# A change to a kernel

A Trainium2 kernel in raw Bass. Each change is traced through the code before it is run; then its result is given, and at the end why.

## The inputs

From the reference program:

~~~python
kernel_name = 'mk_dlrm_tower_d1_rec_r8_a2a0cf'
~~~

The reference program's inputs, by name, type and shape:

~~~text
dense_ctx: float32 [2048, 16]
ids: int32 [2048, 32]
tbl_0: float32 [12500, 16]
tbl_1: float32 [1250, 16]
tbl_2: float32 [125000, 16]
tbl_3: float32 [1000, 16]
tbl_4: float32 [1000, 16]
tbl_5: float32 [1250, 16]
tbl_6: float32 [125000, 16]
tbl_7: float32 [1250, 16]
tbl_8: float32 [12500, 16]
tbl_9: float32 [1000, 16]
tbl_10: float32 [125000, 16]
tbl_11: float32 [1250, 16]
tbl_12: float32 [125000, 16]
tbl_13: float32 [125000, 16]
tbl_14: float32 [1000, 16]
tbl_15: float32 [1250, 16]
tbl_16: float32 [125000, 16]
tbl_17: float32 [1250, 16]
tbl_18: float32 [125000, 16]
tbl_19: float32 [125000, 16]
tbl_20: float32 [125000, 16]
tbl_21: float32 [1000, 16]
tbl_22: float32 [125000, 16]
tbl_23: float32 [1250, 16]
tbl_24: float32 [125000, 16]
tbl_25: float32 [12500, 16]
tbl_26: float32 [1250, 16]
tbl_27: float32 [1000, 16]
tbl_28: float32 [1000, 16]
tbl_29: float32 [1000, 16]
tbl_30: float32 [1000, 16]
tbl_31: float32 [1250, 16]
W_top1: float32 [208, 512]
b_top1: float32 [512]
W_top2: float32 [512, 256]
b_top2: float32 [256]
W_top3: float32 [256, 1]
L0_rec_W0: float32 [32, 32, 64]
L0_rec_W1: float32 [32, 64, 64]
L0_rec_W2: float32 [32, 64, 64]
~~~

## The kernel

This version passes the check below.

~~~python
from contextlib import ExitStack
import concourse.bass as bass
from concourse import mybir
F32 = mybir.dt.float32
BF16 = mybir.dt.bfloat16
I32 = mybir.dt.int32
ALU = mybir.AluOpType
ACT = mybir.ActivationFunctionType
AX = mybir.AxisListType
P = 128
B, M, D, H = 2048, 32, 16, 64
G = B // P
N = 512
DC = N // P
CHUNKS = D // DC
PAIRS = CHUNKS // 2
MQ = M // 4
HH = H // 32
KT = MQ * HH
ZU = 4
BLOCKS = KT // ZU
ZS = 2 * BLOCKS
T0 = 4
XS = 4
LG = 2 * PAIRS
BY_POOL = {(s, BLOCKS - 1, 1) for s in range(3)}
ZPG = LG * ZS - len(BY_POOL)
UPG = LG * BLOCKS
XPG = LG * 2 * HH
ROWS = 2 * M
SQ = M // 2
PARTS = 3
STACK = [(0, 0), (1, 0), (2, 0), (0, 1), (1, 1), (0, 2)]
F1, F2 = 512, 256
DMA = 16
ACC0, ACC1, ACC2 = (0, 1), (2, 0), (1, 2)
def build(nc, dense_t, ids, tables, w0_a, w0_b, w0_squares, w1, w2, wt1, bt1, wt2, bt2, wt3, out):
    x0_dram = nc.dram_tensor("x0_scratch", [ROWS, CHUNKS, N], F32, kind="Internal").ap()
    sq_dram = nc.dram_tensor("squares_scratch", [PARTS, SQ, CHUNKS, N], BF16, kind="Internal").ap()
    ctx = ExitStack()
    with ctx:
        def sb(name, shape, dt=F32):
            return ctx.enter_context(nc.sbuf_tensor(name, shape, dt))
        def sem(name):
            return ctx.enter_context(nc.semaphore(name))
        ident = sb("ident", [P, P])
        idx = sb("idx", [P, M], I32)
        looked_up = sb("looked_up", [P, M * D])
        x0_t = sb("x0_t", [P, N])
        sq_rest = sb("sq_rest", [SQ * CHUNKS, N])
        sq_parts = sb("sq_parts", [SQ * CHUNKS, PARTS, N], BF16)
        x0_b = sb("x0_b", [P, PAIRS, MQ, 2, N])
        xk_pool = sb("xk_pool", [P, N])
        l0_rep = sb("l0_rep", [P, 2, N])
        l0_z = sb("l0_z", [P, PAIRS, T0, 2, N])
        l0_sq = sb("l0_sq", [len(STACK) * SQ, PAIRS, 2, N], BF16)
        z = sb("z", [P, ZS, ZU, N])
        w0_s = sb("w0_s", [P, T0, H])
        w0_t = z[:, 0, 0, 0:T0 * H].rearrange("p (t k) -> p t k", t=T0)
        w_sq = sb("w_sq", [len(STACK) * SQ, H], BF16)
        w_sq_rest = sb("w_sq_rest", [len(STACK) * SQ, H])
        w_sq_parts = sb("w_sq_parts", [len(STACK) * SQ, PARTS, H], BF16)
        w_cin = sb("w_cin", [P, 2, KT, H])
        wt1_s = sb("wt1_s", [P, 2, F1])
        wt2_s = sb("wt2_s", [P, F1 // P, F2])
        wt3_s = sb("wt3_s", [P, F2 // P])
        bt1_s = sb("bt1_s", [P, F1 // P])
        bt2_s = sb("bt2_s", [P, F2 // P])
        zsum = sb("zsum", [P, DC * P])
        zvec = sb("zvec", [P, 3, P])
        zcross = sb("zcross", [P, 2, P])
        mlp_in = sb("mlp_in", [P, 2, P])
        mlp_zvec = [(0, 0, 0), (1, 64, 0), (2, 0, 1)]
        dense_s = mlp_in[H:H + D, 1]
        h1 = sb("h1", [P, F1 // P, P])
        h2 = sb("h2", [P, F2 // P, P])
        y_s = sb("y_s", [1, P])
        acc = ctx.enter_context(nc.psum_tensor("acc", [P, 3, N], F32))
        xk = ctx.enter_context(nc.psum_tensor("xk", [P, XS, N], F32))
        stage = ctx.enter_context(nc.psum_tensor("stage", [P, N], F32))
        weights_loaded = sem("weights_loaded")
        ident_zero = sem("ident_zero")
        ident_ready = sem("ident_ready")
        w0_ready = sem("w0_ready")
        idx_loaded = sem("idx_loaded")
        rows_looked_up = sem("rows_looked_up")
        x0_transposed = sem("x0_transposed")
        x0_in_sbuf = sem("x0_in_sbuf")
        x0_stored = sem("x0_stored")
        sq_first = sem("sq_first")
        sq_second = sem("sq_second")
        sq_left = sem("sq_left")
        sq_third = sem("sq_third")
        sq_stored = sem("sq_stored")
        sq_loaded = [sem(f"sq_loaded{p}") for p in range(PAIRS)]
        w_sq_steps = sem("w_sq_steps")
        w_sq_loaded = sem("w_sq_loaded")
        z0_loaded = [sem(f"z0_loaded{p}") for p in range(PAIRS)]
        rep_loaded = sem("rep_loaded")
        x0b_loaded = [sem(f"x0b_loaded{p}") for p in range(PAIRS)]
        l0_products = sem("l0_products")
        l0_done = sem("l0_done")
        xk_ready = sem("xk_ready")
        xk_pool_ready = sem("xk_pool_ready")
        z_by_pool = sem("z_by_pool")
        z_ready = sem("z_ready")
        z_used = sem("z_used")
        acc0_taken = sem("acc0_taken")
        acc1_taken = sem("acc1_taken")
        zvec_ready = sem("zvec_ready")
        zcross_ready = sem("zcross_ready")
        mlp_in_ready = sem("mlp_in_ready")
        dense_loaded = sem("dense_loaded")
        h1_done = sem("h1_done")
        h1_ready = sem("h1_ready")
        h2_done = sem("h2_done")
        h2_ready = sem("h2_ready")
        y_done = sem("y_done")
        y_ready = sem("y_ready")
        out_stored = sem("out_stored")
        steps_of_sync = sem("steps_of_sync")
        steps_of_pool = sem("steps_of_pool")
        weight_loads = [
            (w0_s, w0_a), (w0_t, w0_b), (w_sq_rest, w0_squares), (w_cin[:, 0], w1), (w_cin[:, 1], w2), (wt1_s[:, 0], wt1[0:P]),
            (wt2_s, wt2), (wt3_s, wt3), (bt1_s, bt1), (bt2_s, bt2),
        ]
        WEIGHTS = DMA * (len(weight_loads) + 1)
        Z0_LOADS = 6
        REP_LOADS = 4
        X0B_LOADS = 4
        def made(s, j, c):
            at = (s, j, c)
            return sum(b <= at and b not in BY_POOL for b in
                       [(i, k, e) for i in range(LG) for k in range(BLOCKS) for e in range(2)])
        def by_pool(s):
            return sum(b[0] <= s for b in BY_POOL)
        block = ctx.enter_context(nc.Block())
        @block.sync
        def _(sp):
            def load_idx(g):
                sp.dma_start(idx[:], ids[bass.ds(g, 1)].rearrange("g r m -> (g r) m")).then_inc(idx_loaded, DMA)
            def store_x0():
                for first in (0, M):
                    dst = x0_dram[first:first + M].rearrange("m c n -> (m c) n")
                    sp.dma_start(dst, x0_t[:]).then_inc(x0_stored, DMA)
            def store_squares():
                sp.dma_start(sq_dram.rearrange("p m c n -> (m c) p n"), sq_parts[:]).then_inc(sq_stored, DMA)
            def load_squares():
                for p in range(PAIRS):
                    for w in range(PARTS):
                        first, count = STACK.index((0, w)), PARTS - w
                        src = sq_dram[0:count, :, 2 * p:2 * p + 2].rearrange("p m c n -> (p m) c n")
                        dst = l0_sq[SQ * first:SQ * (first + count), p]
                        sp.dma_start(dst, src).then_inc(sq_loaded[p], DMA)
            def load_z0(pair):
                rows = x0_dram[:, 2 * pair:2 * pair + 2]
                row = CHUNKS * N
                for j in range(4):
                    shifted = rows[j + 1:j + 1 + M]
                    tiles = T0 if j < 3 else T0 - 1
                    src = bass.AP(shifted.tensor, shifted.offset, [[row, M], [4 * row, tiles], [1, 2 * N]])
                    dst = l0_z[32 * j:32 * j + 32, pair, 0:tiles].rearrange("p t c n -> p t (c n)")
                    sp.dma_start(dst, src).then_inc(z0_loaded[pair], DMA)
                for first in (96, 96 + SQ):
                    sp.dma_start(l0_z[first:first + SQ, pair, T0 - 1], rows[SQ:M]).then_inc(z0_loaded[pair], DMA)
            def load_rep(pair):
                for j in range(4):
                    sp.dma_start(l0_rep[32 * j:32 * j + 32], x0_dram[0:M, 2 * pair:2 * pair + 2]).then_inc(rep_loaded, DMA)
            def load_x0b(pair):
                for j in range(4):
                    first = x0_dram[j:j + 1, 2 * pair:2 * pair + 2]
                    src = bass.AP(first.tensor, first.offset, [[0, 32], [4 * CHUNKS * N, MQ], [1, 2 * N]])
                    dst = x0_b[32 * j:32 * j + 32, pair].rearrange("p m c n -> p m (c n)")
                    sp.dma_start(dst, src).then_inc(x0b_loaded[pair], DMA)
            def load_dense(g):
                sp.dma_start(dense_s, dense_t[bass.ds(g, 1)].rearrange("g d r -> (g d) r")).then_inc(dense_loaded, DMA)
            def iteration(g, front, lookup, mlp):
                def wait(semaphore, value):
                    sp.wait_ge(semaphore, value)
                    sp.sem_inc(steps_of_sync, 1)
                def dense():
                    if mlp:
                        wait(h1_done, g)
                    load_dense(g)
                if not front:
                    dense()
                    return
                wait(rep_loaded, 2 * REP_LOADS * DMA * (g + 1))
                for p in range(PAIRS):
                    wait(z0_loaded[p], Z0_LOADS * DMA * (g + 1))
                    wait(x0b_loaded[p], X0B_LOADS * DMA * (g + 1))
                wait(x0_in_sbuf, g + 2)
                store_x0()
                wait(x0_stored, 2 * DMA * (g + 2))
                wait(l0_done, 2 * g + 1)
                load_rep(0)
                load_z0(0)
                wait(l0_done, 2 * g + 2)
                load_z0(1)
                wait(sq_third, g + 2)
                for p in range(PAIRS):
                    wait(sq_loaded[p], PARTS * DMA * (g + 1))
                store_squares()
                wait(sq_stored, DMA * (g + 2))
                load_squares()
                wait(l0_products, 4 * g + 6)
                load_rep(1)
                dense()
                for p in range(PAIRS):
                    wait(z_ready, ZPG * g + made(2 + p, BLOCKS - 1, 1))
                    if (2 + p, BLOCKS - 1, 1) in BY_POOL:
                        wait(z_by_pool, len(BY_POOL) * g + by_pool(2 + p))
                    load_x0b(p)
                if lookup is not None:
                    wait(rows_looked_up, M * DMA * (g + 3))
                    if lookup:
                        load_idx(g + 3)
            load_idx(0)
            for dst, src in weight_loads:
                sp.dma_start(dst[:], src).then_inc(weights_loaded, DMA)
            sp.dma_start(wt1_s[0:H + D, 1], wt1[P:]).then_inc(weights_loaded, DMA)
            sp.wait_ge(rows_looked_up, M * DMA)
            load_idx(1)
            sp.wait_ge(w_sq_steps, 4)
            for w in range(PARTS):
                rows = slice(SQ * STACK.index((0, w)), SQ * (STACK.index((0, w)) + PARTS - w))
                sp.dma_start(w_sq[rows], w_sq_parts[rows, w]).then_inc(w_sq_loaded, DMA)
            sp.wait_ge(x0_in_sbuf, 1)
            store_x0()
            sp.wait_ge(x0_stored, 2 * DMA)
            load_rep(0)
            load_z0(0)
            sp.wait_ge(sq_third, 1)
            store_squares()
            load_x0b(0)
            sp.wait_ge(sq_stored, DMA)
            load_squares()
            load_z0(1)
            sp.wait_ge(l0_products, 2)
            load_rep(1)
            load_x0b(1)
            sp.wait_ge(rows_looked_up, 2 * M * DMA)
            load_idx(2)
            iteration(0, True, True, False)
            with sp.Fori(1, G - 3) as g:
                iteration(g, True, True, True)
            iteration(G - 3, True, False, True)
            iteration(G - 2, True, None, True)
            iteration(G - 1, False, None, True)
        @block.gpsimd
        def _(pool):
            def look_up(fields):
                for m in fields:
                    pool.indirect_dma_start(
                        out=looked_up[:, m * D:(m + 1) * D], out_offset=None, in_=tables[m],
                        in_offset=bass.IndirectOffsetOnAxis(ap=idx[:, m:m + 1], axis=0),
                    ).then_inc(rows_looked_up, DMA)
            def products(g, pair):
                pool.wait_ge(rep_loaded, REP_LOADS * DMA * (2 * g + pair + 1))
                pool.wait_ge(z0_loaded[pair], Z0_LOADS * DMA * (g + 1))
                for c in range(2):
                    nc.gpsimd.tensor_tensor(
                        l0_z[:, pair, :, c], l0_z[:, pair, :, c], l0_rep[:, c].unsqueeze(1).to_broadcast([P, T0, N]), ALU.mult,
                    ).then_inc(l0_products, 1)
            def cin_block(g, s, fresh=False):
                j, pair = BLOCKS - 1, s % PAIRS
                pool.wait_ge(x0b_loaded[pair], X0B_LOADS * DMA * (g + 1))
                pool.wait_ge(xk_pool_ready, len(BY_POOL) * g + by_pool(s))
                if not (fresh and s == 0):
                    pool.wait_ge(z_used, UPG * g + BLOCKS * s)
                nc.gpsimd.tensor_tensor(
                    z[:, 2 * j + 1], x0_b[:, pair, MQ - ZU:MQ, 1],
                    xk_pool[:].unsqueeze(1).to_broadcast([P, ZU, N]), ALU.mult,
                ).then_inc(z_by_pool, 1)
            def iteration(g, front, lookup, fresh=False):
                quarter = M // 4
                cin_block(g, 0, fresh)
                if lookup:
                    pool.wait_ge(idx_loaded, DMA * (g + 3))
                    pool.wait_ge(x0_transposed, g + 2)
                    pool.sem_inc(steps_of_pool, 1)
                    look_up(range(0, 2 * quarter))
                cin_block(g, 1)
                if front:
                    products(g + 1, 0)
                cin_block(g, 2)
                if lookup:
                    look_up(range(2 * quarter, 3 * quarter))
                if front:
                    products(g + 1, 1)
                if lookup:
                    look_up(range(3 * quarter, M))
            nc.gpsimd.memset(ident[:], 0.0).then_inc(ident_zero, 1)
            pool.wait_ge(ident_zero, 1)
            nc.gpsimd.affine_select(
                out=ident[:], in_=ident[:], compare_op=ALU.not_equal, fill=1.0, base=0,
                pattern=[[-1, P]], channel_multiplier=1,
            ).then_inc(ident_ready, 1)
            pool.wait_ge(idx_loaded, DMA)
            look_up(range(M))
            pool.wait_ge(x0_transposed, 1)
            pool.wait_ge(idx_loaded, 2 * DMA)
            look_up(range(M))
            iteration(0, True, True, fresh=True)
            with pool.Fori(1, G - 2) as g:
                iteration(g, True, True)
            iteration(G - 2, True, False)
            iteration(G - 1, False, False)
        @block.tensor
        def _(pe):
            def transposes(g):
                pe.wait_ge(rows_looked_up, M * DMA * (g + 1))
                by_coord = looked_up[:].rearrange("p (mc q) -> p q mc", q=DC)
                for q in range(DC):
                    last = nc.tensor.transpose(stage[:, q * P:(q + 1) * P], by_coord[:, q], ident[:])
                last.then_inc(x0_transposed, 1)
            def layer0(g, pair):
                to = acc[:, ACC0[pair]]
                pe.wait_ge(l0_products, 4 * g + 2 * pair + 2)
                for t in range(T0):
                    for c in range(2):
                        nc.tensor.matmul(
                            to[64 * c:64 * c + H], w0_s[:, t], l0_z[:, pair, t, c], start=(t == 0), stop=False)
                pe.wait_ge(sq_loaded[pair], PARTS * DMA * (g + 1))
                for c in range(2):
                    last = nc.tensor.matmul(
                        to[64 * c:64 * c + H], w_sq[:], l0_sq[:, pair, c], start=False, stop=True)
                last.then_inc(l0_done, 1)
            def contract(g, s):
                layer, pair = 1 + s // PAIRS, s % PAIRS
                to = acc[:, (ACC0, ACC1, ACC2)[layer][pair]]
                for j in range(BLOCKS):
                    pe.wait_ge(z_ready, ZPG * g + made(s, j, 1))
                    if (s, j, 1) in BY_POOL:
                        pe.wait_ge(z_by_pool, len(BY_POOL) * g + by_pool(s))
                    for u in range(ZU):
                        k = j * ZU + u
                        for c in range(2):
                            last = nc.tensor.matmul(
                                to[64 * c:64 * c + H], w_cin[:, layer - 1, k], z[:, 2 * j + c, u],
                                start=(k == 0), stop=(k == KT - 1),
                            )
                    last.then_inc(z_used, 1)
            def mlp1(g, staged):
                pe.wait_ge(mlp_in_ready, g + 1)
                pe.wait_ge(dense_loaded, DMA * (g + 1))
                pe.wait_ge(x0_in_sbuf, staged)
                pe.wait_ge(sq_first, staged)
                for i in range(F1 // P):
                    cols = slice(i * P, (i + 1) * P)
                    nc.tensor.matmul(stage[:, cols], wt1_s[:, 0, cols], mlp_in[:, 0], start=True, stop=False)
                    last = nc.tensor.matmul(
                        stage[:, cols], wt1_s[0:H + D, 1, cols], mlp_in[0:H + D, 1], start=False, stop=True)
                last.then_inc(h1_done, 1)
            def mlp2(g):
                pe.wait_ge(h1_ready, g + 1)
                for i in range(F2 // P):
                    cols = slice(i * P, (i + 1) * P)
                    for k in range(F1 // P):
                        last = nc.tensor.matmul(stage[:, cols], wt2_s[:, k, cols], h1[:, k], start=(k == 0), stop=(k == F1 // P - 1))
                last.then_inc(h2_done, 1)
            def mlp3(g):
                pe.wait_ge(h2_ready, g + 1)
                for k in range(F2 // P):
                    last = nc.tensor.matmul(stage[0:1, 0:P], wt3_s[:, k:k + 1], h2[:, k], start=(k == 0), stop=(k == F2 // P - 1))
                last.then_inc(y_done, 1)
            def iteration(g, front, mlp):
                if not (isinstance(g, int) and g < 2):
                    pe.wait_ge(y_ready, g - 1)
                if front and mlp:
                    transposes(g + 1)
                if mlp:
                    pe.wait_ge(acc1_taken, 3 * g)
                contract(g, 0)
                if front and not mlp:
                    transposes(g + 1)
                pe.wait_ge(xk_ready, XPG * g + 4)
                pe.wait_ge(acc0_taken, 3 * g + 1)
                contract(g, 1)
                if mlp:
                    mlp1(g - 1, g + 2 if front else G)
                pe.wait_ge(xk_ready, XPG * g + 8)
                pe.wait_ge(acc1_taken, 3 * g + 1)
                contract(g, 2)
                if mlp:
                    mlp2(g - 1)
                if front:
                    pe.wait_ge(xk_ready, XPG * g + 16)
                    pe.wait_ge(acc1_taken, 3 * g + 2)
                    layer0(g + 1, 0)
                pe.wait_ge(xk_ready, XPG * g + 12)
                pe.wait_ge(acc0_taken, 3 * g + 2)
                contract(g, 3)
                if mlp:
                    mlp3(g - 1)
                if front:
                    pe.wait_ge(acc0_taken, 3 * g + 3)
                    layer0(g + 1, 1)
            pe.wait_ge(ident_ready, 1)
            transposes(0)
            pe.wait_ge(w0_ready, 2)
            pe.wait_ge(w_sq_loaded, PARTS * DMA)
            pe.wait_ge(weights_loaded, WEIGHTS)
            layer0(0, 0)
            layer0(0, 1)
            iteration(0, True, False)
            with pe.Fori(1, G - 1) as g:
                iteration(g, True, True)
            iteration(G - 1, False, True)
            pe.wait_ge(y_ready, G - 1)
            mlp1(G - 1, G)
            mlp2(G - 1)
            mlp3(G - 1)
        @block.scalar
        def _(act):
            def x0_out(g):
                act.wait_ge(x0_transposed, g + 1)
                if not (isinstance(g, int) and g == 0):
                    act.wait_ge(x0_stored, 2 * DMA * g)
                    act.wait_ge(sq_stored, DMA * g)
                nc.scalar.activation(x0_t[:], stage[:], ACT.Copy).then_inc(x0_in_sbuf, 1)
                some = stage[0:SQ * CHUNKS]
                nc.scalar.activation(sq_rest[:], some, ACT.Square)
                nc.scalar.activation(sq_parts[:, 0], some, ACT.Square).then_inc(sq_first, 1)
            def second_part(g):
                act.wait_ge(sq_left, g + 1)
                nc.scalar.activation(sq_parts[:, 1], sq_rest[:], ACT.Copy).then_inc(sq_second, 1)
            def xk_tiles(g, s, bank, wait_source, first=False):
                wait_source()
                for h in range(HH):
                    for c in range(2):
                        slot = 2 * h + c
                        if not first:
                            act.wait_ge(z_ready, ZPG * g + made(s - 1, 2 * h + 1, c))
                        src = acc[64 * c + 32 * h:64 * c + 32 * h + 32, bank]
                        for q in range(4):
                            last = nc.scalar.activation(xk[32 * q:32 * q + 32, slot], src, ACT.Relu)
                        last.then_inc(xk_ready, 1)
                        if (s % LG, BLOCKS - 1, c) in BY_POOL and h == HH - 1:
                            if not first:
                                act.wait_ge(z_by_pool, len(BY_POOL) * g + by_pool(s - 1))
                            for q in range(4):
                                last = nc.scalar.activation(xk_pool[32 * q:32 * q + 32], src, ACT.Relu)
                            last.then_inc(xk_pool_ready, 1)
            def after_layer0(g, pair):
                return lambda: act.wait_ge(l0_done, 2 * g + pair + 1)
            def after_step(g, s):
                return lambda: act.wait_ge(z_used, UPG * g + BLOCKS * (s + 1))
            def take(g, layer):
                if not (isinstance(g, int) and g == 0 and layer == 0):
                    act.wait_ge(zvec_ready, 3 * g + layer)
                nc.scalar.activation(zsum[:], acc[:, (ACC0, ACC1, ACC2)[layer][0]], ACT.Relu).then_inc(acc0_taken, 1)
            def cross(g):
                act.wait_ge(zvec_ready, 3 * g + 3)
                if not (isinstance(g, int) and g == 0):
                    act.wait_ge(mlp_in_ready, g)
                for layer, first, tile in mlp_zvec:
                    other = H - first
                    last = nc.scalar.activation(zcross[first:first + H, tile], zvec[other:other + H, layer], ACT.Copy)
                last.then_inc(zcross_ready, 1)
            def h1_out(g):
                act.wait_ge(h1_done, g + 1)
                if not (isinstance(g, int) and g == 0):
                    act.wait_ge(h2_done, g)
                for i in range(F1 // P):
                    last = nc.scalar.activation(h1[:, i], stage[:, i * P:(i + 1) * P], ACT.Relu, bias=bt1_s[:, i:i + 1])
                last.then_inc(h1_ready, 1)
            def h2_out(g):
                act.wait_ge(h2_done, g + 1)
                if not (isinstance(g, int) and g == 0):
                    act.wait_ge(y_done, g)
                for i in range(F2 // P):
                    last = nc.scalar.activation(h2[:, i], stage[:, i * P:(i + 1) * P], ACT.Relu, bias=bt2_s[:, i:i + 1])
                last.then_inc(h2_ready, 1)
            def y_out(g):
                act.wait_ge(y_done, g + 1)
                if not (isinstance(g, int) and g == 0):
                    act.wait_ge(out_stored, DMA * g)
                nc.scalar.activation(y_s[:], stage[0:1, 0:P], ACT.Copy).then_inc(y_ready, 1)
                act.wait_ge(y_ready, g + 1)
                act.dma_start(out[bass.ds(g, 1)].rearrange("g r one -> (g one) r"), y_s[:]).then_inc(out_stored, DMA)
            def iteration(g, front, mlp):
                if front and mlp:
                    x0_out(g + 1)
                xk_tiles(g, 1, ACC0[1], after_layer0(g, 1))
                if front and not mlp:
                    x0_out(g + 1)
                take(g, 0)
                if mlp:
                    cross(g - 1)
                if front:
                    second_part(g + 1)
                xk_tiles(g, 2, ACC1[0], after_step(g, 0))
                take(g, 1)
                xk_tiles(g, 3, ACC1[1], after_step(g, 1))
                if mlp:
                    h1_out(g - 1)
                if front:
                    xk_tiles(g, 4, ACC0[0], after_layer0(g + 1, 0))
                act.wait_ge(z_used, UPG * g + 3 * BLOCKS)
                take(g, 2)
                if mlp:
                    h2_out(g - 1)
                    y_out(g - 1)
            x0_out(0)
            second_part(0)
            act.wait_ge(weights_loaded, WEIGHTS)
            xk_tiles(0, 0, ACC0[0], after_layer0(0, 0), first=True)
            iteration(0, True, False)
            iteration(1, True, True)
            with act.Fori(2, G - 1) as g:
                iteration(g, True, True)
            iteration(G - 1, False, True)
            cross(G - 1)
            h1_out(G - 1)
            h2_out(G - 1)
            y_out(G - 1)
            act.wait_ge(out_stored, DMA * G)
        @block.vector
        def _(dve):
            def products(g, s, j, c, fresh):
                if (s, j, c) in BY_POOL:
                    return
                pair, h, m0 = s % PAIRS, (j * ZU) // MQ, (j * ZU) % MQ
                if s < PAIRS and j == 0:
                    dve.wait_ge(x0b_loaded[pair], X0B_LOADS * DMA * (g + 1))
                if j % (BLOCKS // HH) == 0:
                    dve.wait_ge(xk_ready, XPG * g + 2 * HH * s + 2 * h + c + 1)
                if c == 0 and not (fresh and s == 0):
                    dve.wait_ge(z_used, UPG * g + BLOCKS * (s - 1) + j + 1)
                nc.vector.tensor_tensor(
                    z[:, 2 * j + c], x0_b[:, pair, m0:m0 + ZU, c],
                    xk[:, 2 * h + c].unsqueeze(1).to_broadcast([P, ZU, N]), ALU.mult,
                ).then_inc(z_ready, 1)
            def add_up(g, layer):
                dve.wait_ge(acc0_taken, 3 * g + layer + 1)
                nc.vector.scalar_tensor_tensor(
                    zsum[:], acc[:, (ACC0, ACC1, ACC2)[layer][1]], 0.0, zsum[:], ALU.max, ALU.add,
                ).then_inc(acc1_taken, 1)
            def add_coordinates(g, layer):
                dve.wait_ge(acc1_taken, 3 * g + layer + 1)
                nc.vector.tensor_reduce(
                    zvec[:, layer], zsum[:].rearrange("p (c r) -> p r c", c=DC), AX.X, ALU.add,
                ).then_inc(zvec_ready, 1)
            def add_chunks(g):
                dve.wait_ge(zcross_ready, g + 1)
                if not (isinstance(g, int) and g == 0):
                    dve.wait_ge(h1_done, g)
                for layer, first, tile in mlp_zvec:
                    rows = slice(first, first + H)
                    last = nc.vector.tensor_tensor(mlp_in[rows, tile], zvec[rows, layer], zcross[rows, tile], ALU.add)
                last.then_inc(mlp_in_ready, 1)
            def what_is_left(g):
                dve.wait_ge(sq_first, g + 1)
                nc.vector.tensor_tensor(sq_rest[:], sq_rest[:], sq_parts[:, 0], ALU.subtract).then_inc(sq_left, 1)
            def third_part(g):
                dve.wait_ge(sq_second, g + 1)
                nc.vector.tensor_tensor(sq_parts[:, 2], sq_rest[:], sq_parts[:, 1], ALU.subtract).then_inc(sq_third, 1)
            def finish(g):
                dve.wait_ge(z_used, UPG * (g + 1))
                add_up(g, 2)
                add_coordinates(g, 2)
            def iteration(g, fresh=False, front=True):
                for s in range(LG):
                    for j in range(BLOCKS):
                        for c in range(2):
                            products(g, s, j, c, fresh)
                        if (s, j) == (0, 1) and not fresh:
                            finish(g - 1)
                        if (s, j) == (0 if not fresh else 1, 3) and front:
                            what_is_left(g + 1)
                        if (s, j) == (1, 1):
                            dve.wait_ge(xk_ready, XPG * g + 8)
                            dve.wait_ge(xk_pool_ready, len(BY_POOL) * g + by_pool(1))
                            add_up(g, 0)
                        if (s, j) == (1, 2) and not fresh:
                            add_chunks(g - 1)
                        if (s, j) == (1, 3):
                            if not fresh:
                                dve.wait_ge(mlp_in_ready, g)
                            add_coordinates(g, 0)
                        if (s, j) == (2, 0) and front:
                            third_part(g + 1)
                        if (s, j) == (3, 0):
                            dve.wait_ge(xk_ready, XPG * g + 16)
                            add_up(g, 1)
                        if (s, j) == (3, 1):
                            add_coordinates(g, 1)
            dve.wait_ge(weights_loaded, WEIGHTS)
            nc.vector.tensor_tensor(w0_s[:, 0:T0 - 1], w0_s[:, 0:T0 - 1], w0_t[:, 0:T0 - 1], ALU.add).then_inc(w0_ready, 1)
            pairs = slice(0, P - SQ)
            nc.vector.tensor_tensor(w0_s[pairs, T0 - 1], w0_s[pairs, T0 - 1], w0_t[pairs, T0 - 1], ALU.add).then_inc(w0_ready, 1)
            nc.vector.tensor_copy(w_sq_parts[:, 0], w_sq_rest[:]).then_inc(w_sq_steps, 1)
            dve.wait_ge(w_sq_steps, 1)
            nc.vector.tensor_tensor(w_sq_rest[:], w_sq_rest[:], w_sq_parts[:, 0], ALU.subtract).then_inc(w_sq_steps, 1)
            dve.wait_ge(w_sq_steps, 2)
            nc.vector.tensor_copy(w_sq_parts[:, 1], w_sq_rest[:]).then_inc(w_sq_steps, 1)
            dve.wait_ge(w_sq_steps, 3)
            nc.vector.tensor_tensor(w_sq_parts[:, 2], w_sq_rest[:], w_sq_parts[:, 1], ALU.subtract).then_inc(w_sq_steps, 1)
            what_is_left(0)
            third_part(0)
            for pair in range(PAIRS):
                dve.wait_ge(rep_loaded, REP_LOADS * DMA * (pair + 1))
                dve.wait_ge(z0_loaded[pair], Z0_LOADS * DMA)
                for c in range(2):
                    nc.vector.tensor_tensor(
                        l0_z[:, pair, :, c], l0_z[:, pair, :, c], l0_rep[:, c].unsqueeze(1).to_broadcast([P, T0, N]), ALU.mult,
                    ).then_inc(l0_products, 1)
            dve.wait_ge(w0_ready, 2)
            iteration(0, fresh=True)
            iteration(1)
            with dve.Fori(2, G - 1) as g:
                iteration(g)
            iteration(G - 1, front=False)
            finish(G - 1)
            add_chunks(G - 1)
def kernel(dense_ctx, ids, W_top1, b_top1, W_top2, b_top2, W_top3, L0_rec_W0, L0_rec_W1, L0_rec_W2, **tables):
    import concourse.bacc as bacc
    import numpy as np
    from concourse.bass_utils import run_bass_kernel_spmd
    w0 = np.asarray(L0_rec_W0)
    j, m, t = np.meshgrid(np.arange(4), np.arange(M), np.arange(T0), indexing="ij")
    other = (m + 4 * t + j + 1) % M
    other = np.where((other == (m + M // 2) % M) & (m >= SQ), m, other)
    squares = np.tile(np.arange(SQ), len(STACK))
    def tiles(w):
        w = np.asarray(w).reshape(MQ, 4, HH, 32, H)
        return np.ascontiguousarray(w.transpose(1, 3, 2, 0, 4).reshape(P, KT, H))
    arrays = {
        "dense_t": np.ascontiguousarray(np.asarray(dense_ctx).reshape(G, P, D).transpose(0, 2, 1)),
        "ids": np.asarray(ids).reshape(G, P, M),
        "w0_a": np.ascontiguousarray(w0[m, other].reshape(P, T0, H)),
        "w0_b": np.ascontiguousarray(w0[other, m].reshape(P, T0, H)),
        "w0_squares": np.ascontiguousarray(w0[squares, squares]),
        "w1": tiles(L0_rec_W1),
        "w2": tiles(L0_rec_W2),
        "wt1": np.asarray(W_top1),
        "bt1": np.ascontiguousarray(np.asarray(b_top1).reshape(F1 // P, P).T),
        "wt2": np.ascontiguousarray(np.asarray(W_top2).reshape(F1 // P, P, F2).transpose(1, 0, 2)),
        "bt2": np.ascontiguousarray(np.asarray(b_top2).reshape(F2 // P, P).T),
        "wt3": np.ascontiguousarray(np.asarray(W_top3).reshape(F2 // P, P).T),
    }
    for f in range(M):
        arrays[f"tbl_{f}"] = np.asarray(tables[f"tbl_{f}"])
    nc = bacc.Bacc("TRN2", target_bir_lowering=False, num_devices=1)
    dram = {
        name: nc.dram_tensor(name, a.shape, mybir.dt.from_np(a.dtype), kind="ExternalInput").ap()
        for name, a in arrays.items()
    }
    out = nc.dram_tensor("y", (G, P, 1), F32, kind="ExternalOutput").ap()
    table_aps = [dram.pop(f"tbl_{f}") for f in range(M)]
    build(nc, tables=table_aps, out=out, **dram)
    r = run_bass_kernel_spmd(nc, [arrays], core_ids=[0])
    return r.results[0]["y"].reshape(B, 1)
~~~

## The check

Each version is built for the chip and then run in the instruction-level simulator with its race detector on. The run must end, and the outputs must be finite and agree with the reference within bounds. A version can fail by a data race, a semaphore race, a deadlock, NaN or inf, wrong values, a read of memory that it has not written, or a refusal by the build. The simulator fills memory that was never written with NaN and refuses most reads of bytes that still belong to an earlier tile.

## Change 1, to the kernel above

~~~diff
--- before.py
+++ after.py
@@ -45,11 +45,13 @@
             return ctx.enter_context(nc.semaphore(name))
         ident = sb("ident", [P, P])
         idx = sb("idx", [P, M], I32)
+        idx_1 = sb("idx_1", [P, M], I32)
         looked_up = sb("looked_up", [P, M * D])
         x0_t = sb("x0_t", [P, N])
         sq_rest = sb("sq_rest", [SQ * CHUNKS, N])
         sq_parts = sb("sq_parts", [SQ * CHUNKS, PARTS, N], BF16)
         x0_b = sb("x0_b", [P, PAIRS, MQ, 2, N])
+        looked_up_1 = x0_b[:, 1, 0, 0]
         xk_pool = sb("xk_pool", [P, N])
         l0_rep = sb("l0_rep", [P, 2, N])
         l0_z = sb("l0_z", [P, PAIRS, T0, 2, N])
@@ -57,6 +59,7 @@
         z = sb("z", [P, ZS, ZU, N])
         w0_s = sb("w0_s", [P, T0, H])
         w0_t = z[:, 0, 0, 0:T0 * H].rearrange("p (t k) -> p t k", t=T0)
+        l0_rep_1 = z[:, ZS - 1, 0:2]
         w_sq = sb("w_sq", [len(STACK) * SQ, H], BF16)
         w_sq_rest = sb("w_sq_rest", [len(STACK) * SQ, H])
         w_sq_parts = sb("w_sq_parts", [len(STACK) * SQ, PARTS, H], BF16)
@@ -83,7 +86,9 @@
         ident_ready = sem("ident_ready")
         w0_ready = sem("w0_ready")
         idx_loaded = sem("idx_loaded")
+        idx_1_loaded = sem("idx_1_loaded")
         rows_looked_up = sem("rows_looked_up")
+        rows_1_looked_up = sem("rows_1_looked_up")
         x0_transposed = sem("x0_transposed")
         x0_in_sbuf = sem("x0_in_sbuf")
         x0_stored = sem("x0_stored")
@@ -96,8 +101,8 @@
         w_sq_steps = sem("w_sq_steps")
         w_sq_loaded = sem("w_sq_loaded")
         z0_loaded = [sem(f"z0_loaded{p}") for p in range(PAIRS)]
-        rep_loaded = sem("rep_loaded")
-        x0b_loaded = [sem(f"x0b_loaded{p}") for p in range(PAIRS)]
+        rep_loaded = [sem(f"rep_loaded{p}") for p in range(PAIRS)]
+        x0b_loaded = [[sem(f"x0b_loaded{p}_{i}") for i in range(2)] for p in range(PAIRS)]
         l0_products = sem("l0_products")
         l0_done = sem("l0_done")
         xk_ready = sem("xk_ready")
@@ -163,15 +168,18 @@
                     sp.dma_start(dst, src).then_inc(z0_loaded[pair], DMA)
                 for first in (96, 96 + SQ):
                     sp.dma_start(l0_z[first:first + SQ, pair, T0 - 1], rows[SQ:M]).then_inc(z0_loaded[pair], DMA)
-            def load_rep(pair):
+            def load_rep(pair, to=l0_rep):
                 for j in range(4):
-                    sp.dma_start(l0_rep[32 * j:32 * j + 32], x0_dram[0:M, 2 * pair:2 * pair + 2]).then_inc(rep_loaded, DMA)
+                    sp.dma_start(to[32 * j:32 * j + 32], x0_dram[0:M, 2 * pair:2 * pair + 2]).then_inc(rep_loaded[pair], DMA)
             def load_x0b(pair):
-                for j in range(4):
-                    first = x0_dram[j:j + 1, 2 * pair:2 * pair + 2]
-                    src = bass.AP(first.tensor, first.offset, [[0, 32], [4 * CHUNKS * N, MQ], [1, 2 * N]])
-                    dst = x0_b[32 * j:32 * j + 32, pair].rearrange("p m c n -> p m (c n)")
-                    sp.dma_start(dst, src).then_inc(x0b_loaded[pair], DMA)
+                half = MQ // 2
+                for i in range(2):
+                    for j in range(4):
+                        row = 4 * half * i + j
+                        first = x0_dram[row:row + 1, 2 * pair:2 * pair + 2]
+                        src = bass.AP(first.tensor, first.offset, [[0, 32], [4 * CHUNKS * N, half], [1, 2 * N]])
+                        dst = x0_b[32 * j:32 * j + 32, pair, half * i:half * (i + 1)].rearrange("p m c n -> p m (c n)")
+                        sp.dma_start(dst, src).then_inc(x0b_loaded[pair][i], DMA)
             def load_dense(g):
                 sp.dma_start(dense_s, dense_t[bass.ds(g, 1)].rearrange("g d r -> (g d) r")).then_inc(dense_loaded, DMA)
             def iteration(g, front, lookup, mlp):
@@ -185,10 +193,11 @@
                 if not front:
                     dense()
                     return
-                wait(rep_loaded, 2 * REP_LOADS * DMA * (g + 1))
                 for p in range(PAIRS):
+                    wait(rep_loaded[p], REP_LOADS * DMA * (g + 1))
                     wait(z0_loaded[p], Z0_LOADS * DMA * (g + 1))
-                    wait(x0b_loaded[p], X0B_LOADS * DMA * (g + 1))
+                    for i in range(2):
+                        wait(x0b_loaded[p][i], X0B_LOADS * DMA * (g + 1))
                 wait(x0_in_sbuf, g + 2)
                 store_x0()
                 wait(x0_stored, 2 * DMA * (g + 2))
@@ -212,15 +221,16 @@
                         wait(z_by_pool, len(BY_POOL) * g + by_pool(2 + p))
                     load_x0b(p)
                 if lookup is not None:
-                    wait(rows_looked_up, M * DMA * (g + 3))
+                    wait(rows_looked_up, M * DMA * (g + 2))
                     if lookup:
                         load_idx(g + 3)
             load_idx(0)
+            sp.dma_start(idx_1[:], ids[1]).then_inc(idx_1_loaded, DMA)
             for dst, src in weight_loads:
                 sp.dma_start(dst[:], src).then_inc(weights_loaded, DMA)
             sp.dma_start(wt1_s[0:H + D, 1], wt1[P:]).then_inc(weights_loaded, DMA)
             sp.wait_ge(rows_looked_up, M * DMA)
-            load_idx(1)
+            load_idx(2)
             sp.wait_ge(w_sq_steps, 4)
             for w in range(PARTS):
                 rows = slice(SQ * STACK.index((0, w)), SQ * (STACK.index((0, w)) + PARTS - w))
@@ -232,15 +242,13 @@
             load_z0(0)
             sp.wait_ge(sq_third, 1)
             store_squares()
-            load_x0b(0)
+            load_rep(1, l0_rep_1)
+            load_z0(1)
             sp.wait_ge(sq_stored, DMA)
             load_squares()
-            load_z0(1)
-            sp.wait_ge(l0_products, 2)
-            load_rep(1)
+            load_x0b(0)
+            sp.wait_ge(x0_transposed, 2)
             load_x0b(1)
-            sp.wait_ge(rows_looked_up, 2 * M * DMA)
-            load_idx(2)
             iteration(0, True, True, False)
             with sp.Fori(1, G - 3) as g:
                 iteration(g, True, True, True)
@@ -249,14 +257,14 @@
             iteration(G - 1, False, None, True)
         @block.gpsimd
         def _(pool):
-            def look_up(fields):
+            def look_up(fields, to=looked_up, by=idx, done=rows_looked_up):
                 for m in fields:
                     pool.indirect_dma_start(
-                        out=looked_up[:, m * D:(m + 1) * D], out_offset=None, in_=tables[m],
-                        in_offset=bass.IndirectOffsetOnAxis(ap=idx[:, m:m + 1], axis=0),
-                    ).then_inc(rows_looked_up, DMA)
+                        out=to[:, m * D:(m + 1) * D], out_offset=None, in_=tables[m],
+                        in_offset=bass.IndirectOffsetOnAxis(ap=by[:, m:m + 1], axis=0),
+                    ).then_inc(done, DMA)
             def products(g, pair):
-                pool.wait_ge(rep_loaded, REP_LOADS * DMA * (2 * g + pair + 1))
+                pool.wait_ge(rep_loaded[pair], REP_LOADS * DMA * (g + 1))
                 pool.wait_ge(z0_loaded[pair], Z0_LOADS * DMA * (g + 1))
                 for c in range(2):
                     nc.gpsimd.tensor_tensor(
@@ -264,7 +272,7 @@
                     ).then_inc(l0_products, 1)
             def cin_block(g, s, fresh=False):
                 j, pair = BLOCKS - 1, s % PAIRS
-                pool.wait_ge(x0b_loaded[pair], X0B_LOADS * DMA * (g + 1))
+                pool.wait_ge(x0b_loaded[pair][1], X0B_LOADS * DMA * (g + 1))
                 pool.wait_ge(xk_pool_ready, len(BY_POOL) * g + by_pool(s))
                 if not (fresh and s == 0):
                     pool.wait_ge(z_used, UPG * g + BLOCKS * s)
@@ -273,23 +281,20 @@
                     xk_pool[:].unsqueeze(1).to_broadcast([P, ZU, N]), ALU.mult,
                 ).then_inc(z_by_pool, 1)
             def iteration(g, front, lookup, fresh=False):
-                quarter = M // 4
                 cin_block(g, 0, fresh)
                 if lookup:
-                    pool.wait_ge(idx_loaded, DMA * (g + 3))
+                    pool.wait_ge(idx_loaded, DMA * (g + 2))
                     pool.wait_ge(x0_transposed, g + 2)
                     pool.sem_inc(steps_of_pool, 1)
-                    look_up(range(0, 2 * quarter))
+                    look_up(range(0, M // 2))
                 cin_block(g, 1)
                 if front:
                     products(g + 1, 0)
                 cin_block(g, 2)
                 if lookup:
-                    look_up(range(2 * quarter, 3 * quarter))
+                    look_up(range(M // 2, M))
                 if front:
                     products(g + 1, 1)
-                if lookup:
-                    look_up(range(3 * quarter, M))
             nc.gpsimd.memset(ident[:], 0.0).then_inc(ident_zero, 1)
             pool.wait_ge(ident_zero, 1)
             nc.gpsimd.affine_select(
@@ -298,9 +303,9 @@
             ).then_inc(ident_ready, 1)
             pool.wait_ge(idx_loaded, DMA)
             look_up(range(M))
-            pool.wait_ge(x0_transposed, 1)
-            pool.wait_ge(idx_loaded, 2 * DMA)
-            look_up(range(M))
+            pool.wait_ge(idx_1_loaded, DMA)
+            look_up(range(M), looked_up_1, idx_1, rows_1_looked_up)
+            pool.wait_ge(l0_products, 4)
             iteration(0, True, True, fresh=True)
             with pool.Fori(1, G - 2) as g:
                 iteration(g, True, True)
@@ -309,8 +314,13 @@
         @block.tensor
         def _(pe):
             def transposes(g):
-                pe.wait_ge(rows_looked_up, M * DMA * (g + 1))
-                by_coord = looked_up[:].rearrange("p (mc q) -> p q mc", q=DC)
+                if isinstance(g, int) and g == 1:
+                    rows = looked_up_1
+                    pe.wait_ge(rows_1_looked_up, M * DMA)
+                else:
+                    rows = looked_up
+                    pe.wait_ge(rows_looked_up, M * DMA * (1 if isinstance(g, int) and g == 0 else g))
+                by_coord = rows[:].rearrange("p (mc q) -> p q mc", q=DC)
                 for q in range(DC):
                     last = nc.tensor.transpose(stage[:, q * P:(q + 1) * P], by_coord[:, q], ident[:])
                 last.then_inc(x0_transposed, 1)
@@ -367,13 +377,11 @@
             def iteration(g, front, mlp):
                 if not (isinstance(g, int) and g < 2):
                     pe.wait_ge(y_ready, g - 1)
-                if front and mlp:
+                if front:
                     transposes(g + 1)
                 if mlp:
                     pe.wait_ge(acc1_taken, 3 * g)
                 contract(g, 0)
-                if front and not mlp:
-                    transposes(g + 1)
                 pe.wait_ge(xk_ready, XPG * g + 4)
                 pe.wait_ge(acc0_taken, 3 * g + 1)
                 contract(g, 1)
@@ -480,11 +488,9 @@
                 act.wait_ge(y_ready, g + 1)
                 act.dma_start(out[bass.ds(g, 1)].rearrange("g r one -> (g one) r"), y_s[:]).then_inc(out_stored, DMA)
             def iteration(g, front, mlp):
-                if front and mlp:
+                if front:
                     x0_out(g + 1)
                 xk_tiles(g, 1, ACC0[1], after_layer0(g, 1))
-                if front and not mlp:
-                    x0_out(g + 1)
                 take(g, 0)
                 if mlp:
                     cross(g - 1)
@@ -522,8 +528,8 @@
                 if (s, j, c) in BY_POOL:
                     return
                 pair, h, m0 = s % PAIRS, (j * ZU) // MQ, (j * ZU) % MQ
-                if s < PAIRS and j == 0:
-                    dve.wait_ge(x0b_loaded[pair], X0B_LOADS * DMA * (g + 1))
+                if s < PAIRS and c == 0 and j < 2:
+                    dve.wait_ge(x0b_loaded[pair][j], X0B_LOADS * DMA * (g + 1))
                 if j % (BLOCKS // HH) == 0:
                     dve.wait_ge(xk_ready, XPG * g + 2 * HH * s + 2 * h + c + 1)
                 if c == 0 and not (fresh and s == 0):
@@ -599,12 +605,12 @@
             nc.vector.tensor_tensor(w_sq_parts[:, 2], w_sq_rest[:], w_sq_parts[:, 1], ALU.subtract).then_inc(w_sq_steps, 1)
             what_is_left(0)
             third_part(0)
-            for pair in range(PAIRS):
-                dve.wait_ge(rep_loaded, REP_LOADS * DMA * (pair + 1))
+            for pair, replicated in enumerate((l0_rep, l0_rep_1)):
+                dve.wait_ge(rep_loaded[pair], REP_LOADS * DMA)
                 dve.wait_ge(z0_loaded[pair], Z0_LOADS * DMA)
                 for c in range(2):
                     nc.vector.tensor_tensor(
-                        l0_z[:, pair, :, c], l0_z[:, pair, :, c], l0_rep[:, c].unsqueeze(1).to_broadcast([P, T0, N]), ALU.mult,
+                        l0_z[:, pair, :, c], l0_z[:, pair, :, c], replicated[:, c].unsqueeze(1).to_broadcast([P, T0, N]), ALU.mult,
                     ).then_inc(l0_products, 1)
             dve.wait_ge(w0_ready, 2)
             iteration(0, fresh=True)
~~~

### Trace

1. Hunks in order.
- Adds `idx_1` [128,32] int32.
- Adds `looked_up_1`, a view of `x0_b[:, 1, 0, 0]`, and `l0_rep_1`, a view of `z[:, 7, 0:2]`.
- Adds `idx_1_loaded` and `rows_1_looked_up`. `rep_loaded` becomes one per pair, and `x0b_loaded` one per pair and half.
- `load_rep` takes a target. `load_x0b` issues two halves of four DMAs.
- The sync iteration gets the new waits, and the `rows_looked_up` target moves from g+3 to g+2.
- The sync prologue is reordered: `idx_1` load, `load_idx(2)`, pair 1 replication into `l0_rep_1`, and `load_x0b(1)` behind `x0_transposed` 2.
- Pool: parametrised `look_up`, new wait targets, the field split becomes two halves, and `l0_products` 4 is awaited before iteration 0.
- PE: `transposes(1)` reads `looked_up_1` and moves ahead of `contract(0, 0)`. ACT: `x0_out(1)` moves ahead of `xk_tiles(0, 1)`.
- DVE: waits per half in `products`; the prologue uses the two replicas.

2. Space. In bytes per partition: `z` 65536, `x0_b` 65536, `l0_z` 32768 make 163840. `l0_rep` 4096, `l0_sq` 4096, `w_cin` 8192, `wt1_s` 4096, `wt2_s` 4096 bring 188416. `xk_pool`, `x0_t`, `sq_rest`, `looked_up`, `zsum`, `h1` at 2048 each bring 200704. `sq_parts` 3072, `zvec` 1536, `w0_s`, `zcross`, `mlp_in`, `h2` at 1024 each, `ident`, `y_s` at 512 each bring 210432. `idx` 128, the square weights 768 and the small tiles 32 bring 211360. `idx_1` makes 211488, against about 208 KiB by the Trainium skill's SBUF page. It fits with about 1.5 KB over, which leaves room for small padding.

3. `looked_up_1` has shape [128,512], and M*D = 512, so fields 0 to 31 fill it. Who writes it before `transposes(1)`? Pool waits `idx_1_loaded` 16, issues 32 lookups with `rows_1_looked_up`, and PE waits 32*16 = 512, all of them. `ids[1]` is [128,32], matching `idx_1`.

4. Does `load_x0b(1)` overwrite those rows too early? Sync waits `x0_transposed` 2, whose increment sits on the last of the four transposes of group 1; the Trainium skill's TensorE page says matmuls complete in program order. The overwrite is ordered. DVE and Pool read pair 1 only behind `x0b_loaded[1][i]`.

5. Can that sync wait hang? PE reaches `transposes(1)` after `layer0(0, 0)` and `layer0(0, 1)`. Those need `l0_products` 4, both `sq_loaded` and the weights. Sync has issued both replicas, both `load_z0` and `load_squares` before waiting. DVE runs `third_part(0)` before it waits for `rep_loaded[1]`, so sync's `sq_third` 1 arrives. Pool issues group 1's lookups before its `l0_products` wait. No cycle.

6. `l0_rep_1` lies in z slot 7. Its first other writer is Pool's `cin_block(0, 0)`, at 2*3+1 = 7. It has no `z_used` wait when fresh, but `pool.wait_ge(l0_products, 4)` comes first, and the fourth product is the last DVE read of the replica. DVE's fresh products at s = 0 write slots 0 to 6 only, because (0,3,1) belongs to Pool. `w0_t` is in slot 0 and does not meet the replica. The wait closes it.

7. `l0_rep` reuse. The removed prologue wait `l0_products` 2 protected a second load into `l0_rep`; that load now goes elsewhere. In iteration 0 `load_rep(0)` follows `l0_done` 1, which follows `l0_products` 2. `load_rep(1)` follows `l0_products` 6, both Pool products of pair 0. For g+1 = 1 Pool asks each `rep_loaded` for 128; each gets 64 in the prologue and 64 in iteration 0. In the middle, g = 7 asks 64*9, and eight loop loads plus the prologue give it.

8. Lookup counts. `looked_up` gets group 0 (512), then iteration g adds group g+2. PE waits 512 for group 0 and 512*g for group g: 1024 for group 2, 7680 for group 15. Pool iterations 0 to 13 give 14*512 + 512 = 7680. `idx_loaded`: group 0 gives 16, group 2 gives 32, iteration g = 0 asks 32, g = 1 asks 48 after `load_idx(3)`, g = 13 asks 240, and 2+13 loads give 240. Sync waits 512*(g+2) before overwriting `idx`: 1024 at g = 0, 7680 at g = 13. Pool overwrites `looked_up` behind `x0_transposed` g+2, later than the transpose that last read it. Each further increment depends on sync's next index load, so those waits admit no stray increments.

9. `load_x0b`: half 4, row 16*i + j, stride four rows, so m = 4*(4i+k)+j, landing in slots 4i to 4i+3. DVE j = 0 and 2 have m0 = 0, j = 1 and 3 have m0 = 4; it waits half 0 at j = 0 and half 1 at j = 1, with c = 1 following on that queue. Pool's block reads slots 4 to 7 and waits half 1. Each semaphore gets 64 a group, as asked. The reload still follows `z_ready` and `z_by_pool`.

10. `stage`: does the earlier `transposes(1)` meet ACT's reads of `x0_out(0)`? PE has passed `l0_products` 4; DVE produced it after `what_is_left(0)` waited `sq_first`, carried by the last reader of `stage`, and ScalarE is strict FIFO by the Trainium skill. `transposes(2)` in iteration 1 comes after PE's `xk_ready` 8, which ACT gives after `x0_out(1)`. Both closed.

11. ACT's `x0_out(1)` overwrites `x0_t`, `sq_rest` and `sq_parts`; it waits `x0_stored` 32 and `sq_stored` 16, the latter after `sq_third`, DVE's last read. It waits for PE only on `transposes(1)`, which precedes `contract(0, 0)` and needs nothing from `xk_tiles(0, 1)`. `second_part(1)` needs DVE at (1,3), which needs `xk_ready` 8, given earlier in ACT's order.

12. `x0_dram` is overwritten in iteration 0 only after waits on both `rep_loaded`, both `z0_loaded` and all four `x0b_loaded`. Every prologue reader is covered. `l0_products` is counted by DVE to 4 and then by Pool, now ordered by Pool's wait.

13. No fault was found. The riskiest new access is the replica in z slot 7, closed by `pool.wait_ge(l0_products, 4)`; next is the row buffer inside `x0_b`, closed by `sp.wait_ge(x0_transposed, 2)`. The forecast is a pass, with some doubt over the tight SBUF sum.

Verdict before the run: it passes the check (chance of passing: 88 in 100).

### Result

The version passed the check.

## Why change 1 passed

A near version failed with a semaphore race:

~~~text
SemaphoreRace: SP (I-86) increments semaphore 120:rep_loaded from 64 to 80 and is not ordered after DVE (I-2378)'s wait for it >= 64, which can be met by SP (I-74) (incremented it to 16), SP (I-75) (incremented it to 32), SP (I-76) (incremented it to 48), SP (I-77) (incremented it to 64) and also by SP (I-75) (incremented it to 32), SP (I-76) (incremented it to 48), SP (I-77) (incremented it to 64) and this update: on hardware the wait may pass after either.
~~~

From that version to this one (the hunks that bear on the fault; 8 others are left out):

~~~diff
--- before.py
+++ after.py
@@ -98,5 +102,5 @@
         w_sq_loaded = sem("w_sq_loaded")
         z0_loaded = [sem(f"z0_loaded{p}") for p in range(PAIRS)]
-        rep_loaded = sem("rep_loaded")
+        rep_loaded = [sem(f"rep_loaded{p}") for p in range(PAIRS)]
         x0b_loaded = [[sem(f"x0b_loaded{p}_{i}") for i in range(2)] for p in range(PAIRS)]
         l0_products = sem("l0_products")
@@ -167,5 +171,5 @@
             def load_rep(pair, to=l0_rep):
                 for j in range(4):
-                    sp.dma_start(to[32 * j:32 * j + 32], x0_dram[0:M, 2 * pair:2 * pair + 2]).then_inc(rep_loaded, DMA)
+                    sp.dma_start(to[32 * j:32 * j + 32], x0_dram[0:M, 2 * pair:2 * pair + 2]).then_inc(rep_loaded[pair], DMA)
             def load_x0b(pair):
                 half = MQ // 2
@@ -190,6 +194,6 @@
                     dense()
                     return
-                wait(rep_loaded, 2 * REP_LOADS * DMA * (g + 1))
                 for p in range(PAIRS):
+                    wait(rep_loaded[p], REP_LOADS * DMA * (g + 1))
                     wait(z0_loaded[p], Z0_LOADS * DMA * (g + 1))
                     for i in range(2):
@@ -254,12 +258,12 @@
         @block.gpsimd
         def _(pool):
-            def look_up(fields):
+            def look_up(fields, to=looked_up, by=idx, done=rows_looked_up):
                 for m in fields:
                     pool.indirect_dma_start(
-                        out=looked_up[:, m * D:(m + 1) * D], out_offset=None, in_=tables[m],
-                        in_offset=bass.IndirectOffsetOnAxis(ap=idx[:, m:m + 1], axis=0),
-                    ).then_inc(rows_looked_up, DMA)
+                        out=to[:, m * D:(m + 1) * D], out_offset=None, in_=tables[m],
+                        in_offset=bass.IndirectOffsetOnAxis(ap=by[:, m:m + 1], axis=0),
+                    ).then_inc(done, DMA)
             def products(g, pair):
-                pool.wait_ge(rep_loaded, REP_LOADS * DMA * (2 * g + pair + 1))
+                pool.wait_ge(rep_loaded[pair], REP_LOADS * DMA * (g + 1))
                 pool.wait_ge(z0_loaded[pair], Z0_LOADS * DMA * (g + 1))
                 for c in range(2):
@@ -599,5 +607,5 @@
             third_part(0)
             for pair, replicated in enumerate((l0_rep, l0_rep_1)):
-                dve.wait_ge(rep_loaded, REP_LOADS * DMA * (pair + 1))
+                dve.wait_ge(rep_loaded[pair], REP_LOADS * DMA)
                 dve.wait_ge(z0_loaded[pair], Z0_LOADS * DMA)
                 for c in range(2):
~~~

The easiest place to break was the replica load. The passing kernel held its prologue `load_rep(1)` behind `sp.wait_ge(l0_products, 2)`, which DVE can satisfy only after its wait for pair 0. The change drops that wait: `load_rep(1, l0_rep_1)` now goes out while `load_rep(0)` may still be in flight.

The near version did the same with one `rep_loaded`. Four loads of 16 make 64, so DVE's first wait, `REP_LOADS * DMA * (pair + 1)` at pair 0, asked exactly that. The message names an SP increment from 64 to 80, I-86, that is not ordered after DVE's wait for 64; I-86 is likely the first pair-1 load. The wait could then pass on three pair-0 loads and one of pair 1, with part of `l0_rep` still missing. The rule comes from the message; the Trainium skill's DMA page gives the same warning for two DMAs in flight that share a semaphore.

Here `.then_inc(rep_loaded[pair], DMA)` gives each pair its own count, and DVE, Pool and sync wait on it per pair. The next increments of a pair come late enough: `load_rep(0)` follows `l0_done` 1, and `load_rep(1)` follows `l0_products` 6, which Pool reaches after waiting for 4.

On a chip. No chip run of this version is shown, and a pass in the simulator leaves that open.

The trace in hindsight. The forecast was right. Step 7 came nearest to the deciding place: it gave the 64 and 128 per pair and the late reloads. It did not ask whether a pair-1 load could meet DVE's pair-0 wait, the very fault of the near version, so the per-pair semaphores were counted but their purpose was not stated.

Step 8 is false in "Sync waits 512*(g+2) before overwriting `idx`: 1024 at g = 0, 7680 at g = 13": the wait is 7680 at g = 13, but `iteration(G - 3, True, False, True)` has `lookup` False, so no index load follows it; the last overwrite is at g = 12, after a wait for 7168.

The pass settles the doubt over the SBUF sum of step 2.

To carry over. When a change removes a wait between two loads that share a semaphore, check whether the second load's increments can meet the wait meant for the first, and that groups of loads in flight together, where each group is waited for on its own, do not share a semaphore.
